# PSUM accumulation order of the SSM output (skip term and state sums on the tensor engine), with a new choice of states forced through a diagonal

A Trainium2 kernel in raw Bass, reviewed for correctness before it was run.

## The reference

~~~python
import numpy as np
import jax
import jax.numpy as jnp
def _softmax(x, axis=-1):
    return jax.nn.softmax(x, axis=axis)
def _gelu(x):
    return jax.nn.gelu(x, approximate=True)
def _silu(x):
    return jax.nn.silu(x)
def _sigmoid(x):
    return jax.nn.sigmoid(x)
def _layernorm(x, axis=-1, eps=1e-05):
    m = jnp.mean(x, axis=axis, keepdims=True)
    v = jnp.var(x, axis=axis, keepdims=True)
    return (x - m) / jnp.sqrt(v + eps)
def _scatter_add(tgt, idx, src, axis=0):
    return tgt.at[idx].add(src)
def _segment_sum(src, seg, n):
    return jax.ops.segment_sum(src, seg, n)
kernel_name = 'mk_cond_seq_d2_seqx_r4_6193a2'
def setup_inputs(seed: int=0):
    np.random.seed(seed)
    _w = jnp.asarray
    def _rec_inputs():
        import jax
        import jax.numpy as jnp
        _rk = jax.random.key(seed)
        x = -0.0002928 + 1 * jax.random.normal(jax.random.fold_in(_rk, 1), (8, 256, 256), jnp.float32)
        _lenS = 256 - jax.random.randint(jax.random.fold_in(_rk, 7), (8,), 0, max(1, 256 // 4) + 1, jnp.int32)
        _lenS2 = 256 - jax.random.randint(jax.random.fold_in(_rk, 8), (8,), 0, max(1, 256 // 4) + 1, jnp.int32)
        cond_1024 = 0.0061147 + 1.02565 * jax.random.normal(jax.random.fold_in(_rk, 11), (8, 256), jnp.float32)
        return (x, cond_1024)
    x, cond_1024 = _rec_inputs()
    def _L0_cond_setup():
        import jax, jax.numpy as jnp
        import numpy as np
        D = 256
        H = 16
        HD = 4 * D
        B, T = (4, 256)
        EPS = 1e-05
        def _layernorm(x, g, b):
            mu = jnp.mean(x, axis=-1, keepdims=True)
            var = jnp.mean(jnp.square(x - mu), axis=-1, keepdims=True)
            return (x - mu) * jax.lax.rsqrt(var + EPS) * g + b
        def _attention(x, Wqkv, Wproj, bproj):
            b, t, c = x.shape
            hd = c // H
            qkv = (x @ Wqkv).reshape(b, t, 3, H, hd).transpose(2, 0, 3, 1, 4)
            q, k, v = (qkv[0], qkv[1], qkv[2])
            scale = hd ** (-0.5)
            scores = jnp.einsum('bhqd,bhkd->bhqk', q, k) * scale
            causal = jnp.tril(jnp.ones((t, t), bool))
            scores = jnp.where(causal, scores, -jnp.inf)
            attn = jax.nn.softmax(scores, axis=-1)
            out = jnp.einsum('bhqk,bhkd->bhqd', attn, v)
            out = out.transpose(0, 2, 1, 3).reshape(b, t, c)
            return out @ Wproj + bproj
        key = jax.random.key(seed)
        ks = jax.random.split(key, 12)
        s = 0.02
        return {'x': jax.random.normal(ks[0], (B, T, D), jnp.float32), 'condition': jax.random.normal(ks[1], (B, D), jnp.float32), 'Wqkv': jax.random.normal(ks[2], (D, 3 * D), jnp.float32) * s, 'Wproj': jax.random.normal(ks[3], (D, D), jnp.float32) * s, 'bproj': jnp.zeros((D,), jnp.float32), 'W1': jax.random.normal(ks[4], (D, HD), jnp.float32) * s, 'b1': jnp.zeros((HD,), jnp.float32), 'W2': jax.random.normal(ks[5], (HD, D), jnp.float32) * s, 'b2': jnp.zeros((D,), jnp.float32), 'g1': jnp.ones((D,), jnp.float32), 'be1': jnp.zeros((D,), jnp.float32), 'g2': jnp.ones((D,), jnp.float32), 'be2': jnp.zeros((D,), jnp.float32), 'Wada': jax.random.normal(ks[6], (D, 6 * D), jnp.float32) * s, 'bada': jax.random.normal(ks[7], (6 * D,), jnp.float32) * s}
    _L0_cond_all = _L0_cond_setup()
    _L0_cond_in = {k: v for k, v in _L0_cond_all.items() if k in ('Wqkv', 'Wproj', 'bproj', 'W1', 'b1', 'W2', 'b2', 'g1', 'be1', 'g2', 'be2', 'Wada', 'bada')}
    del _L0_cond_all
    def _L1_cond_setup():
        import jax, jax.numpy as jnp
        import numpy as np
        B, L, D_MODEL, COND = (2, 512, 256, 256)
        D_STATE, EXPAND = (64, 2)
        D_INNER = EXPAND * D_MODEL
        MLP_H = 2 * D_MODEL
        EPS = 1e-05
        def _adaln(x, c, w, b):
            mod = (c @ w + b)[:, None, :]
            shift, scale, gate = jnp.split(mod, 3, axis=-1)
            mu = jnp.mean(x, axis=-1, keepdims=True)
            var = jnp.var(x, axis=-1, keepdims=True)
            normed = (x - mu) * jax.lax.rsqrt(var + EPS) * (1.0 + scale) + shift
            return (normed, gate)
        def _ssm(h, in_w, xproj_w, dt_bias, A_log, Dskip, out_w):
            xz = h @ in_w
            xs, z = jnp.split(xz, 2, axis=-1)
            xs = jax.nn.silu(xs)
            proj = xs @ xproj_w
            dt = jax.nn.softplus(proj[..., :D_INNER] + dt_bias)
            Bm = proj[..., D_INNER:D_INNER + D_STATE]
            Cm = proj[..., D_INNER + D_STATE:]
            A = -jnp.exp(A_log)
            def step(hst, ins):
                dt_t, B_t, C_t, x_t = ins
                dA = jnp.exp(dt_t[:, :, None] * A)
                hst = hst * dA + (dt_t * x_t)[:, :, None] * B_t[:, None, :]
                y_t = jnp.einsum('bds,bs->bd', hst, C_t)
                return (hst, y_t)
            tm = lambda a: jnp.swapaxes(a, 0, 1)
            h0 = jnp.zeros((h.shape[0], D_INNER, D_STATE), h.dtype)
            _, ys = jax.lax.scan(step, h0, (tm(dt), tm(Bm), tm(Cm), tm(xs)))
            y = jnp.swapaxes(ys, 0, 1) + xs * Dskip
            return y * jax.nn.silu(z) @ out_w
        key = jax.random.key(seed)
        ks = jax.random.split(key, 24)
        p = lambda i, shape, s=0.02: jax.random.normal(ks[i], shape, jnp.float32) * s
        inp = {'x': jax.random.normal(ks[0], (B, L, D_MODEL), jnp.float32), 'c': jax.random.normal(ks[1], (B, COND), jnp.float32), 'adaln_mamba_w': p(2, (COND, 3 * D_MODEL)), 'adaln_mamba_b': jnp.zeros((3 * D_MODEL,), jnp.float32), 'adaln_mlp_w': p(3, (COND, 3 * D_MODEL)), 'adaln_mlp_b': jnp.zeros((3 * D_MODEL,), jnp.float32), 'mlp_w1': p(4, (D_MODEL, MLP_H)), 'mlp_w2': p(5, (D_MODEL, MLP_H)), 'mlp_w3': p(6, (MLP_H, D_MODEL))}
        a_init = jnp.log(jnp.tile(jnp.arange(1, D_STATE + 1, dtype=jnp.float32), (D_INNER, 1)))
        for j, pre in enumerate(['fwd', 'bwd']):
            o = 7 + 6 * j
            inp[f'{pre}_in_w'] = p(o, (D_MODEL, 2 * D_INNER))
            inp[f'{pre}_xproj_w'] = p(o + 1, (D_INNER, D_INNER + 2 * D_STATE))
            inp[f'{pre}_dt_bias'] = jnp.zeros((D_INNER,), jnp.float32)
            inp[f'{pre}_A_log'] = a_init
            inp[f'{pre}_D'] = jnp.ones((D_INNER,), jnp.float32)
            inp[f'{pre}_out_w'] = p(o + 2, (D_INNER, D_MODEL))
        return inp
    _L1_cond_all = _L1_cond_setup()
    _L1_cond_in = {k: v for k, v in _L1_cond_all.items() if k in ('adaln_mamba_w', 'adaln_mamba_b', 'adaln_mlp_w', 'adaln_mlp_b', 'mlp_w1', 'mlp_w2', 'mlp_w3', 'fwd_in_w', 'fwd_xproj_w', 'fwd_dt_bias', 'fwd_A_log', 'fwd_D', 'fwd_out_w', 'bwd_in_w', 'bwd_xproj_w', 'bwd_dt_bias', 'bwd_A_log', 'bwd_D', 'bwd_out_w')}
    del _L1_cond_all
    return {'x': x, 'cond_1024': cond_1024, 'L0_cond_Wqkv': _L0_cond_in['Wqkv'], 'L0_cond_Wproj': _L0_cond_in['Wproj'], 'L0_cond_bproj': _L0_cond_in['bproj'], 'L0_cond_W1': _L0_cond_in['W1'], 'L0_cond_b1': _L0_cond_in['b1'], 'L0_cond_W2': _L0_cond_in['W2'], 'L0_cond_b2': _L0_cond_in['b2'], 'L0_cond_g1': _L0_cond_in['g1'], 'L0_cond_be1': _L0_cond_in['be1'], 'L0_cond_g2': _L0_cond_in['g2'], 'L0_cond_be2': _L0_cond_in['be2'], 'L0_cond_Wada': _L0_cond_in['Wada'], 'L0_cond_bada': _L0_cond_in['bada'], 'L1_cond_adaln_mamba_w': _L1_cond_in['adaln_mamba_w'], 'L1_cond_adaln_mamba_b': _L1_cond_in['adaln_mamba_b'], 'L1_cond_adaln_mlp_w': _L1_cond_in['adaln_mlp_w'], 'L1_cond_adaln_mlp_b': _L1_cond_in['adaln_mlp_b'], 'L1_cond_mlp_w1': _L1_cond_in['mlp_w1'], 'L1_cond_mlp_w2': _L1_cond_in['mlp_w2'], 'L1_cond_mlp_w3': _L1_cond_in['mlp_w3'], 'L1_cond_fwd_in_w': _L1_cond_in['fwd_in_w'], 'L1_cond_fwd_xproj_w': _L1_cond_in['fwd_xproj_w'], 'L1_cond_fwd_dt_bias': _L1_cond_in['fwd_dt_bias'], 'L1_cond_fwd_A_log': _L1_cond_in['fwd_A_log'], 'L1_cond_fwd_D': _L1_cond_in['fwd_D'], 'L1_cond_fwd_out_w': _L1_cond_in['fwd_out_w'], 'L1_cond_bwd_in_w': _L1_cond_in['bwd_in_w'], 'L1_cond_bwd_xproj_w': _L1_cond_in['bwd_xproj_w'], 'L1_cond_bwd_dt_bias': _L1_cond_in['bwd_dt_bias'], 'L1_cond_bwd_A_log': _L1_cond_in['bwd_A_log'], 'L1_cond_bwd_D': _L1_cond_in['bwd_D'], 'L1_cond_bwd_out_w': _L1_cond_in['bwd_out_w']}
def reference(x, cond_1024, L0_cond_Wqkv, L0_cond_Wproj, L0_cond_bproj, L0_cond_W1, L0_cond_b1, L0_cond_W2, L0_cond_b2, L0_cond_g1, L0_cond_be1, L0_cond_g2, L0_cond_be2, L0_cond_Wada, L0_cond_bada, L1_cond_adaln_mamba_w, L1_cond_adaln_mamba_b, L1_cond_adaln_mlp_w, L1_cond_adaln_mlp_b, L1_cond_mlp_w1, L1_cond_mlp_w2, L1_cond_mlp_w3, L1_cond_fwd_in_w, L1_cond_fwd_xproj_w, L1_cond_fwd_dt_bias, L1_cond_fwd_A_log, L1_cond_fwd_D, L1_cond_fwd_out_w, L1_cond_bwd_in_w, L1_cond_bwd_xproj_w, L1_cond_bwd_dt_bias, L1_cond_bwd_A_log, L1_cond_bwd_D, L1_cond_bwd_out_w):
    import jax
    import jax.numpy as jnp
    def _L0_cond_ref(x, condition, Wqkv, Wproj, bproj, W1, b1, W2, b2, g1, be1, g2, be2, Wada, bada):
        import jax, jax.numpy as jnp
        import numpy as np
        D = 256
        H = 16
        HD = 4 * D
        B, T = (4, 256)
        EPS = 1e-05
        def _layernorm(x, g, b):
            mu = jnp.mean(x, axis=-1, keepdims=True)
            var = jnp.mean(jnp.square(x - mu), axis=-1, keepdims=True)
            return (x - mu) * jax.lax.rsqrt(var + EPS) * g + b
        def _attention(x, Wqkv, Wproj, bproj):
            b, t, c = x.shape
            hd = c // H
            qkv = (x @ Wqkv).reshape(b, t, 3, H, hd).transpose(2, 0, 3, 1, 4)
            q, k, v = (qkv[0], qkv[1], qkv[2])
            scale = hd ** (-0.5)
            scores = jnp.einsum('bhqd,bhkd->bhqk', q, k) * scale
            causal = jnp.tril(jnp.ones((t, t), bool))
            scores = jnp.where(causal, scores, -jnp.inf)
            attn = jax.nn.softmax(scores, axis=-1)
            out = jnp.einsum('bhqk,bhkd->bhqd', attn, v)
            out = out.transpose(0, 2, 1, 3).reshape(b, t, c)
            return out @ Wproj + bproj
        mod = jax.nn.silu(condition) @ Wada + bada
        sh_a, sc_a, gt_a, sh_m, sc_m, gt_m = jnp.split(mod, 6, axis=1)
        xn = _layernorm(x, g1, be1)
        xm = xn * (1.0 + sc_a[:, None, :]) + sh_a[:, None, :]
        x = x + gt_a[:, None, :] * _attention(xm, Wqkv, Wproj, bproj)
        xn = _layernorm(x, g2, be2)
        xm = xn * (1.0 + sc_m[:, None, :]) + sh_m[:, None, :]
        h = jax.nn.gelu(xm @ W1 + b1, approximate=False)
        x = x + gt_m[:, None, :] * (h @ W2 + b2)
        return x
    def _L1_cond_ref(x, c, adaln_mamba_w, adaln_mamba_b, adaln_mlp_w, adaln_mlp_b, mlp_w1, mlp_w2, mlp_w3, fwd_in_w, fwd_xproj_w, fwd_dt_bias, fwd_A_log, fwd_D, fwd_out_w, bwd_in_w, bwd_xproj_w, bwd_dt_bias, bwd_A_log, bwd_D, bwd_out_w):
        import jax, jax.numpy as jnp
        import numpy as np
        B, L, D_MODEL, COND = (2, 512, 256, 256)
        D_STATE, EXPAND = (64, 2)
        D_INNER = EXPAND * D_MODEL
        MLP_H = 2 * D_MODEL
        EPS = 1e-05
        def _adaln(x, c, w, b):
            mod = (c @ w + b)[:, None, :]
            shift, scale, gate = jnp.split(mod, 3, axis=-1)
            mu = jnp.mean(x, axis=-1, keepdims=True)
            var = jnp.var(x, axis=-1, keepdims=True)
            normed = (x - mu) * jax.lax.rsqrt(var + EPS) * (1.0 + scale) + shift
            return (normed, gate)
        def _ssm(h, in_w, xproj_w, dt_bias, A_log, Dskip, out_w):
            xz = h @ in_w
            xs, z = jnp.split(xz, 2, axis=-1)
            xs = jax.nn.silu(xs)
            proj = xs @ xproj_w
            dt = jax.nn.softplus(proj[..., :D_INNER] + dt_bias)
            Bm = proj[..., D_INNER:D_INNER + D_STATE]
            Cm = proj[..., D_INNER + D_STATE:]
            A = -jnp.exp(A_log)
            def step(hst, ins):
                dt_t, B_t, C_t, x_t = ins
                dA = jnp.exp(dt_t[:, :, None] * A)
                hst = hst * dA + (dt_t * x_t)[:, :, None] * B_t[:, None, :]
                y_t = jnp.einsum('bds,bs->bd', hst, C_t)
                return (hst, y_t)
            tm = lambda a: jnp.swapaxes(a, 0, 1)
            h0 = jnp.zeros((h.shape[0], D_INNER, D_STATE), h.dtype)
            _, ys = jax.lax.scan(step, h0, (tm(dt), tm(Bm), tm(Cm), tm(xs)))
            y = jnp.swapaxes(ys, 0, 1) + xs * Dskip
            return y * jax.nn.silu(z) @ out_w
        h, gate = _adaln(x, c, adaln_mamba_w, adaln_mamba_b)
        h_fwd = _ssm(h, fwd_in_w, fwd_xproj_w, fwd_dt_bias, fwd_A_log, fwd_D, fwd_out_w)
        h_bwd = jnp.flip(_ssm(jnp.flip(h, 1), bwd_in_w, bwd_xproj_w, bwd_dt_bias, bwd_A_log, bwd_D, bwd_out_w), 1)
        x = x + gate * (h_fwd + h_bwd)
        h, gate = _adaln(x, c, adaln_mlp_w, adaln_mlp_b)
        mlp_out = jax.nn.silu(h @ mlp_w1) * (h @ mlp_w2) @ mlp_w3
        return x + gate * mlp_out
    x = _L0_cond_ref(x, cond_1024, L0_cond_Wqkv, L0_cond_Wproj, L0_cond_bproj, L0_cond_W1, L0_cond_b1, L0_cond_W2, L0_cond_b2, L0_cond_g1, L0_cond_be1, L0_cond_g2, L0_cond_be2, L0_cond_Wada, L0_cond_bada)
    x = _L1_cond_ref(x, cond_1024, L1_cond_adaln_mamba_w, L1_cond_adaln_mamba_b, L1_cond_adaln_mlp_w, L1_cond_adaln_mlp_b, L1_cond_mlp_w1, L1_cond_mlp_w2, L1_cond_mlp_w3, L1_cond_fwd_in_w, L1_cond_fwd_xproj_w, L1_cond_fwd_dt_bias, L1_cond_fwd_A_log, L1_cond_fwd_D, L1_cond_fwd_out_w, L1_cond_bwd_in_w, L1_cond_bwd_xproj_w, L1_cond_bwd_dt_bias, L1_cond_bwd_A_log, L1_cond_bwd_D, L1_cond_bwd_out_w)
    return x
_drawn_inputs = setup_inputs
def setup_inputs(seed=0):
    import zlib
    import numpy as np
    out = dict(_drawn_inputs(seed))
    spreads = {'L0_cond_bproj': (0.0, 0.1),
     'L0_cond_b1': (0.0, 0.1),
     'L0_cond_b2': (0.0, 0.1),
     'L0_cond_g1': (1.0, 0.2),
     'L0_cond_be1': (0.0, 0.1),
     'L0_cond_g2': (1.0, 0.2),
     'L0_cond_be2': (0.0, 0.1),
     'L1_cond_adaln_mamba_b': (0.0, 0.1),
     'L1_cond_adaln_mlp_b': (0.0, 0.1),
     'L1_cond_fwd_dt_bias': (0.0, 0.1),
     'L1_cond_fwd_D': (1.0, 0.2),
     'L1_cond_bwd_dt_bias': (0.0, 0.1),
     'L1_cond_bwd_D': (1.0, 0.2)}
    factors = {}
    for name, (base, spread) in spreads.items():
        noise = np.random.default_rng([zlib.crc32(name.encode()), seed]).standard_normal(out[name].shape)
        drawn = base * np.exp(spread * noise) if base else spread * noise
        out[name] = jnp.asarray(drawn.astype(out[name].dtype))
    for name, factor in factors.items():
        out[name] = (out[name] * factor).astype(out[name].dtype)
    return out
~~~

## The kernel before

This version passed the check below.

Parts that the change does not touch are left out, as marked.

~~~python
import math
import numpy as np
import concourse.bass as bass
from concourse import mybir
from contextlib import ExitStack
class Flow:
    def __init__(self, sem, per, start=0):
        self.sem, self.per, self.start = sem, per, start
    def at(self, rnd, k):
        return rnd * self.per + (self.start + k)
def cond_transformer_mamba_kernel(
    nc, x, columns, rows, A_log, Wqkv, Wproj, W1, W2, Wada, wmamba, wglu, glu_w1, glu_w2, glu_w3,
    f_in, f_xproj, f_out, b_in, b_xproj, b_out, out, gate_rows,
):
    f32, bf16 = mybir.dt.float32, mybir.dt.bfloat16
    ALU, ACT, AX = mybir.AluOpType, mybir.ActivationFunctionType, mybir.AxisListType
    P = 128
    B, T, D = x.shape
    H = 16
    HD = D // H
    HP = 32
    KD = D // P
    NB = T
    NBLK = B
    TT = NB // P
    KF = W1.shape[1] // P
    DI = f_out.shape[0]
    KI = DI // P
    NS = A_log.shape[1] // (2 * KI)
    KG = glu_w1.shape[1] // P
    KQ = H * HP // P
    EPS = 1e-5
    LN_EXP = "natural_log_exp_and_others"
    NEG = -1e30
    NR = 4
    BEHIND = 3
    BY_DIAGONAL = ((1, 3, 22, 23, 24, 25, 26, 27, 61, 63), (1, 3, 55, 57, 59, 61, 63))
    by_pool = lambda d, n: n % 2 == 1 and n in BY_DIAGONAL[d]
    by_act = lambda d, n: sum(not by_pool(d, k) for k in range(n))
    FED = 4
    NT, NU = 4, 2
    NF, LEAD, AHEAD = 4, 3, 2
    LN_ATT, LN_MLP, LN_SSM, LN_GLU = range(4)
    RES_ATT, RES_MLP, RES_GLU = range(3)
    GATE_SSM, GATE_GLU = 0, 1
    LIGHT, HEAVY, LONG, WIDE, AMONG = 1.0, 2.0, 2.0, 3.5, 1.0
    STEPS = dict(norm=6, qkv=11, heads0=21, heads1=37, proj=5, up=12, down=10, ins=12, dts=24, post=10, glu=17)
    ROOM = dict(norm=[HEAVY, LIGHT, HEAVY, HEAVY, LIGHT, LIGHT], qkv=[HEAVY] * 10 + [LIGHT], heads0=[LIGHT] * STEPS["heads0"], heads1=[LIGHT] * STEPS["heads1"],
                proj=[LIGHT, HEAVY, HEAVY, LIGHT, HEAVY], up=[HEAVY] * 8 + [LIGHT, LIGHT, LONG, LIGHT], down=[HEAVY] * 8 + [LIGHT, HEAVY],
                ins=[HEAVY] * 8 + [LIGHT, LIGHT, LONG, LIGHT], dts=[HEAVY] * 12 + [LIGHT] * 3 + [HEAVY] + [WIDE] * 5 + [HEAVY] * 2 + [LIGHT],
                post=[HEAVY, LIGHT, LIGHT] + [HEAVY] * 4 + [LIGHT, HEAVY, LIGHT], glu=[HEAVY] * 4 + [LIGHT, LONG] + [HEAVY] * 4 + [LIGHT] + [HEAVY] * 4 + [LIGHT, HEAVY])
    FIRST_HALF, LAST_HALF, HEADS_BEFORE = 8, (127, 120), 16
    BANK_U, BANK_Y, BANK_P = 0, 4, 6
    def stage(chain, name, *part):
        return [(chain, name, k) for k in range(*(part or (STEPS[name],)))]
    def meanwhile(mine, others):
        steps, done = [], 0
        for k, step in enumerate(mine):
            steps.append(step)
            upto = len(others) * (k + 1) // len(mine)
            steps += others[done:upto]
            done = upto
        return steps
    def order(d, has_prev, has_next):
        if d == 0:
            first = has_next * (stage("first", "norm") + stage("first", "qkv") + stage("first", "heads0") + stage("first", "heads1", 0, HEADS_BEFORE))
            if not has_prev:
                return stage("own", "ins") + stage("own", "dts") + first
            return (stage("own", "ins", 0, 10) + meanwhile(stage("last", "post"), stage("own", "ins", 10, 12))
                    + stage("own", "dts", 0, 2) + meanwhile(stage("own", "dts", 2, 14), stage("last", "norm", 0, 4))
                    + stage("own", "dts", 14, 17) + stage("last", "norm", 4, 5) + stage("own", "dts", 17, 18) + stage("last", "norm", 5, 6)
                    + stage("own", "dts", 18, STEPS["dts"]) + stage("last", "glu") + first)
        if not has_next:
            return stage("last", "post")
        return (stage("first", "heads1", HEADS_BEFORE, STEPS["heads1"]) + stage("last", "post")
                + sum([stage("first", name) for name in ("proj", "norm", "up", "down", "norm", "ins", "dts")], []))
    class Plan:
        def __init__(self, d, has_prev, has_next):
            self.steps = order(d, has_prev, has_next)
            rooms = [self.room(j) for j in range(len(self.steps))]
            self.behind = [[] for i in range(2 * NS)]
            start = 2 if d == 1 and has_next else FIRST_HALF
            end = LAST_HALF[d]
            rest = sum(r for r, step in zip(rooms, self.steps) if step[1][:5] != "heads")
            heads = sum(step[1][:5] == "heads" for step in self.steps) + 1
            at, scale = float(start), (end - start - heads) / rest
            for j, step in enumerate(self.steps):
                if step[1][:5] == "heads":
                    i = math.ceil(at)
                    at = i + 1
                else:
                    i = int(at)
                    at += rooms[j] * scale
                self.behind[i].append(j)
        def state_after(self, step):
            j = self.steps.index(step)
            return min(next(i for i in range(2 * NS) if j in self.behind[i]) // 2 + FED + 1, NS)
        def room(self, j):
            chain, name, k = self.steps[j]
            if 0 < j and self.steps[j - 1][0] != chain and j + 1 < len(self.steps) and self.steps[j + 1][0] != chain:
                return AMONG
            return ROOM[name][k]
    def interleave(state, chains, plan, before=None):
        for i in range(2 * NS):
            state(i // 2, i % 2)
            for j in plan.behind[i]:
                if before:
                    before(j)
                next(chains[plan.steps[j][0]])
    x_tiles = x.rearrange("b (h p) d -> p (b h) d", p=P)
    out_tiles = out.rearrange("b (h p) d -> p (b h) d", p=P)
    ctx = ExitStack()
    with ctx:
        def sb(name, shape, dt=f32):
            return ctx.enter_context(nc.sbuf_tensor(name, shape, dt))
        def sem(name):
            return ctx.enter_context(nc.semaphore(name))
        def flow(name, per=1, start=0):
            return Flow(sem(name), per, start)
        wq = sb("wq", [P, KD, H, HP])
        wk = sb("wk", [P, KD, H, HP])
        wv = sb("wv", [P, KD, D])
        wproj = sb("wproj", [P, KD, D])
        w1 = sb("w1", [P, KD, KF * P])
        w2 = sb("w2", [P, KF, D])
        w_in = [sb(f"w_in{d}", [P, KD, 2 * DI]) for d in range(2)]
        w_xp = [sb(f"w_xp{d}", [P, KI, DI + 2 * NS]) for d in range(2)]
        w_out = [sb(f"w_out{d}", [P, KI, D]) for d in range(2)]
        wg1 = sb("wg1", [P, KD, KG * P])
        wg2 = sb("wg2", [P, KD, KG * P])
        wg3 = sb("wg3", [P, KG, D])
        col_in = sb("col_in", [P, columns.shape[1]])
        cols = [0]
        def column(*shape):
            at, n = cols[0], int(np.prod(shape))
            cols[0] += n
            part = col_in[:, at:at + n]
            return part if len(shape) == 1 else part.rearrange("p (a b) -> p a b", b=shape[1])
        cond_col = column(KD, B)
        mod_bias = column(8, KD)
        ln_g, ln_b = column(2, KD), column(2, KD)
        b1_col = column(KF)
        dtb_col, D_col = column(2, KI), column(2, KI)
        A = sb("A", [P, 2, KI, NS])
        ident = sb("ident", [P, P])
        ident_b = sb("ident_b", [P, P], bf16)
        causal_b = sb("causal_b", [P, P], bf16)
        ones = sb("ones", [NS + 1, P])
        ones_row, ones_bias = ones[0:1, :], ones[NS:NS + 1, :]
        zeros = sb("zeros", [P, KI])
        skip_diag = sb("skip_diag", [P, 2, KI, P])
        mod_scale = sb("mod_scale", [P, 4, KD, B])
        mod_shift = sb("mod_shift", [P, 4, KD, B])
        gate_l0 = sb("gate_l0", [P, 2, D])
        gate_l1 = sb("gate_l1", [P, 2, D])
        x_att, x_ssm, x_glu = (sb(f"x_{n}", [P, TT, D]) for n in ("att", "ssm", "glu"))
        hT = sb("hT", [P, KD, NB])
        hT_ssm = sb("hT_ssm", [P, KD, NB])
        stats = sb("stats", [P, TT, 6])
        mv = sb("mv", [P, TT, 2])
        rstd = sb("rstd", [P, TT])
        neg_mean, offset = sb("neg_mean", [P, TT]), sb("offset", [P, TT])
# ... lines 163 to 176 left out
        BT = sb("BT", [P, 2, TT, NS])
# ... lines 178 to 183 left out
        c_dram = nc.dram_tensor("c_dram", [2, NS, NB], f32, kind="Internal").ap()
# ... lines 185 to 200 left out
        ps = ctx.enter_context(nc.psum_tensor("ps", [P, 8, 2 * NB], f32))
# ... lines 202 to 219 left out
        NH = (4, 2)
        NG = H // NH[0] + H // NH[1]
# ... lines 222 to 243 left out
        def _(sp):
# ... lines 245 to 309 left out
            write_rows(0, 0)
            period(0, False, True)
            with sp.Fori(1, NBLK - 1) as b:
                period(b, True, True)
            period(NBLK - 1, True, False)
            store(NBLK - 1)
            sp.wait_ge(out_done.sem, out_done.at(NBLK - 1, 16))
        N_ATT, N_QKV, N_MODS, N_MLP, N_SSM, N_LATE = 16 * 2, 16 * 2, 16 * 4, 16 * 4, 16 * 3, 16 * 7
# ... lines 318 to 321 left out
        def r_known(p, n):
            return p * NS + n if isinstance(p, int) and p == 0 else NS
        @block.gpsimd
        def _(pool):
# ... lines 326 to 359 left out
            def scan_pass(p, d, last):
                for n in range(NS):
                    if n % 2 == 1 and n + NF < NS:
                        forcing(p, d, n + NF)
                    elif n % 2 == 1 and not last:
                        forcing(p + 1, 1 - d, n + NF - NS)
                    times_C(p, n)
            for n in range(1, NF, 2):
                forcing(0, 0, n)
            for d in range(2):
                scan_pass(d, d, False)
            with pool.Fori(1, NBLK - 1) as b:
                for d in range(2):
                    scan_pass(b * 2 + d, d, False)
            for d in range(2):
                scan_pass(2 * (NBLK - 1) + d, d, d == 1)
        @block.scalar
        def _(act):
# ... lines 378 to 402 left out
            def heads(b, ti):
                keys = P * (ti + 1)
                for i in range(4 * len(groups(ti)) + 5):
                    if i % 4 == 3 and i // 4 < len(groups(ti)):
                        g = groups(ti)[i // 4]
                        act.wait_ge(max_ready.sem, max_ready.at(b, g + 1))
# ... lines 409 to 424 left out
            def prepare(p, d):
# ... lines 426 to 432 left out
                for i in range(STEPS["dts"]):
                    if i % 2 == 1 and 7 <= i < 7 + 2 * KI:
                        m = (i - 7) // 2
                        act.wait_ge(dt_mm.sem, dt_mm.at(p, m + 1))
# ... lines 437 to 471 left out
            def forcing(p, d, n):
# ... lines 473 to 480 left out
                for j in range(TT):
                    if n in BY_DIAGONAL[d]:
                        done = act.activation(uBT[:, n % NF, j, 0:P], ident[:, :], ACT.Copy, scale=BT[:, d, j, n:n + 1])
                for j in range(0 if n in BY_DIAGONAL[d] else TT - n % 2):
                    done = act.activation(uBT[:, n % NF, j, :], uT[:, d, j * DI:(j + 1) * DI], ACT.Copy, scale=BT[:, d, j, n:n + 1])
                done.then_inc(uBT_ready.sem, 1)
            def decays(p, d, n, e):
                lo, hi = (1, NB) if d == 0 else (0, NB - 1)
                edge = 0 if d == 0 else NB - 1
                if n == 0 and e == 0:
                    act.wait_ge(dt_ready.sem, dt_ready.at(p, 1))
                if r_known(p, n) >= NT:
                    act.wait_ge(scan_done.sem, scan_done.at(p * NS + n, (2 if n < NT else e + 1) - 2 * NT))
                if n < NT and e == 0:
                    act.activation(dA[:, n, :, edge], zeros[:, :], ACT.Copy)
                for c in range(2 * e, 2 * e + 2):
# ... lines 497 to 511 left out
            def period(b, has_prev, has_next):
# ... lines 513 to 523 left out
                plan = Plan(0, has_prev, has_next)
                scan_pass(b, 0, forward, plan, False)
                plan = Plan(1, has_prev, has_next)
                backwards = dict(first=backward(), last=last(b, 0))
# ... lines 528 to 539 left out
            for n in range(AHEAD):
                for e in range(2):
                    decays(0, 0, n, e)
            period(0, False, True)
            with act.Fori(1, NBLK - 1) as b:
                period(b, True, True)
            period(NBLK - 1, True, False)
            for _ in post(2 * NBLK - 1):
                pass
# ... lines 549 to 551 left out
        def _(dve):
# ... lines 553 to 643 left out
            def heads(b, ti):
                keys, nk, nh, mine = P * (ti + 1), ti + 1, NH[ti], groups(ti)
                for i in range(4 * len(mine) + 5):
                    if i % 4 == 3 and 1 <= i // 4 < 1 + len(mine):
                        j = i // 4 - 1
                        g, first_c = mine[j], j // 4 * nh
# ... lines 650 to 653 left out
                        dve.tensor_tensor(o_sb[:, ti, :].rearrange("p (a c e) -> p a c e", c=4, e=HD)[:, first_c:first_c + nh, j % 4, :],
                                          heads_out[:, :, 0:HD], rsum[:, 0:nh].unsqueeze(2).to_broadcast([P, nh, HD]), ALU.mult).then_inc(o_raw.sem, 1)
                    if i % 4 == 1 and 1 <= i // 4 < 1 + len(mine):
                        g = mine[i // 4 - 1]
                        dve.wait_ge(probsT_mm.sem, probsT_mm.at(b, g + 1))
                        if g >= 1:
                            dve.wait_ge(pv_mm.sem, pv_mm.at(b, g))
                        dve.tensor_copy(probsT[:, :], ps[:, BANK_P + g % 2, :]).then_inc(probsT_ready.sem, 1)
                    if i % 4 == 1 and i // 4 < len(mine):
                        g = mine[i // 4]
                        dve.wait_ge(score_mm.sem, score_mm.at(b, g + 1))
                        if g >= 1:
                            dve.wait_ge(probs_ready.sem, probs_ready.at(b, heads_until(g)))
                        dve.tensor_reduce(nmax[:, 0:nh], ps[:, BANK_P + g % 2, :].rearrange("p (e t) -> p e t", t=keys),
                                          AX.X, ALU.max, negate=True).then_inc(max_ready.sem, 1)
                    yield
            def project(b):
# ... lines 671 to 770 left out
            def state_of(p, d, very_first):
                way = slice(None) if d == 0 else slice(None, None, -1)
                def state(n, e):
                    r = p * NS + n
                    if n == BEHIND and e == 1 and not very_first:
                        gate_y(p - 1, 1 - d)
                    dve.wait_ge(y_mm.sem, y_mm.at(r, e + 1 - 2 * NR))
# ... lines 778 to 783 left out
            def period(b, has_prev, has_next):
# ... lines 785 to 798 left out
                backwards = dict(first=backward(), last=last(b, 0))
                interleave(state_of(2 * b + 1, 1, False), backwards, plan)
            for i, _ in enumerate(layer0(0)):
                if i == 0:
# ... lines 803 to 808 left out
            for _ in prepare(0, 0):
                pass
            period(0, False, True)
            with dve.Fori(1, NBLK - 1) as b:
                period(b, True, True)
            period(NBLK - 1, True, False)
            gate_y(2 * NBLK - 1, 1)
            for _ in post(NBLK - 1, 1):
# ... lines 817 to 820 left out
        def _(pe):
# ... lines 822 to 831 left out
            def other_modulations():
# ... lines 833 to 837 left out
                for i, (w, cn, col) in enumerate(((wada, 1, 2), (wada, 1, 5), (wada1[0], 0, 2), (wada1[1], 0, 2))):
                    o = ps[0:B, 1 + i // 2, (i % 2) * D:(i % 2 + 1) * D]
                    for k in range(KD):
                        pe.matmul(o, conds[cn][:, k, :], w[:, k, col * D:(col + 1) * D], start=(k == 0), stop=False)
                        yield
                    last = pe.matmul(o, ones_row[:, 0:B], gate_bias[:, i, :], start=False, stop=True)
                last.then_inc(mods_mm, 1)
                yield
# ... lines 846 to 864 left out
            def to_tokens(bank, j, act_T, w, ks, kn, bias=None):
                o = ps[:, bank, j * D:(j + 1) * D]
                if bias is not None and ks[0] == 0:
                    pe.matmul(o, ones_bias, bias, start=True, stop=False)
                for k in ks:
                    last = pe.matmul(o, act_T[:, k, j * P:(j + 1) * P], w[:, k, :], start=(k == 0 and bias is None), stop=(k == kn - 1))
                return last
            def norm(b, s):
# ... lines 873 to 894 left out
            def heads(b, ti):
                keys, nk, nh, mine = P * (ti + 1), ti + 1, NH[ti], groups(ti)
                for i in range(4 * len(mine) + 5):
                    if i % 4 == 2 and 1 <= i // 4 < 1 + len(mine):
                        j = i // 4 - 1
                        g = mine[j]
# ... lines 901 to 906 left out
                        last.then_inc(pv_mm.sem, 1)
                    if i % 4 == 0 and 1 <= i // 4 < 1 + len(mine):
                        g = mine[i // 4 - 1]
                        pe.wait_ge(probs_ready.sem, probs_ready.at(b, heads_until(g + 1)))
# ... lines 911 to 914 left out
                        last.then_inc(probsT_mm.sem, 1)
                    if i % 4 == 0 and i // 4 < len(mine):
                        j = i // 4
                        g = mine[j]
# ... lines 919 to 924 left out
                        for e in range(nh):
                            pe.matmul(ps[:, BANK_P + g % 2, e * keys + ti * P:e * keys + (ti + 1) * P], ident_b[:, :], causal_b[:, :],
                                      start=(e == 0), stop=False, skip_group_check=True)
                        for e in range(nh):
                            c = j // 4 * nh + e
                            last = pe.matmul(ps[:, BANK_P + g % 2, e * keys:(e + 1) * keys], qT[rows, c, ti * P:(ti + 1) * P], kT[rows, c, 0:keys],
                                             start=False, stop=(e == nh - 1), skip_group_check=True)
                        last.then_inc(score_mm.sem, 1)
                    yield
# ... lines 934 to 961 left out
                    yield
            def prepare(p, d, b):
                for i in range(STEPS["ins"]):
                    if i == 0:
                        pe.wait_ge(hT_ready[LN_SSM].sem, hT_ready[LN_SSM].at(b, 1))
                    if i < KI:
                        if i >= 2:
                            pe.wait_ge(in_raw.sem, in_raw.at(p, i - 1))
                        product(i, lambda k: w_in[d][:, k, i * P:(i + 1) * P], hT_ssm, range(KD), KD).then_inc(in_mm.sem, 1)
                    elif i < KI + TT * KD:
                        j, k = (i - KI) // KD, (i - KI) % KD
                        if k == 0:
                            pe.wait_ge(in_raw.sem, in_raw.at(p, KI - 1 + j))
                        last = pe.matmul(ps[:, BANK_P + j, :], hT_ssm[:, k, j * P:(j + 1) * P], w_in[d][:, k, DI:2 * DI],
                                         start=(k == 0), stop=(k == KD - 1))
                        if k == KD - 1:
                            last.then_inc(in_mm.sem, 1)
                    yield
                for i in range(STEPS["dts"]):
                    if i == 0:
                        pe.wait_ge(in_ready.sem, in_ready.at(p, 1))
                    if i < 2:
                        for k in range(i * 2, i * 2 + 2):
                            last = pe.matmul(ps[0:NS, BANK_P, 0:NB], w_xp[d][:, k, DI + NS:DI + 2 * NS], xsT[:, k, :],
                                             start=(k == 0), stop=(k == KI - 1))
                        if i == 1:
                            last.then_inc(c_mm.sem, 1)
                    elif i < 4:
                        j = i - 2
                        for k in range(KI):
                            last = pe.matmul(ps[:, BANK_P + 1, j * NS:(j + 1) * NS], xsT[:, k, j * P:(j + 1) * P], w_xp[d][:, k, DI:DI + NS],
                                             start=(k == 0), stop=(k == KI - 1))
                        if i == 3:
                            last.then_inc(BT_mm.sem, 1)
                    elif i < 4 + 2 * KI:
                        m = (i - 4) // 2
                        if i == 4:
                            pe.wait_ge(c_ready.sem, c_ready.at(p, 1))
                        if i == 6:
                            pe.wait_ge(BT_ready.sem, BT_ready.at(p, 1))
                        if i >= 8 and i % 2 == 0:
                            pe.wait_ge(pre_ready.sem, pre_ready.at(p, m - 1))
                        last = product(m, lambda k: w_xp[d][:, k, m * P:(m + 1) * P], xsT, range(i % 2 * 2, i % 2 * 2 + 2), KI)
                        if i % 2 == 1:
                            last.then_inc(dt_mm.sem, 1)
                    if i == 21:
                        pe.wait_ge(u_ready.sem, u_ready.at(p, 1))
                        for j in range(TT):
                            for c in range(KI):
                                last = pe.transpose(ps[:, BANK_P + j, c * P:(c + 1) * P], pre[:, c, j * P:(j + 1) * P], ident[:, :])
                        last.then_inc(uT_mm.sem, 1)
                    if i == 23:
                        pe.wait_ge(uT_ready.sem, uT_ready.at(p, 1))
                    yield
            def post(b, d):
                for i in range(STEPS["post"]):
                    if i == 0:
                        pe.wait_ge(g_ready.sem, g_ready.at(2 * b + d, 1))
                        for c in range(KI):
                            for j in range(TT):
                                o = c % 2 * NB + j * P
                                last = pe.transpose(ps[:, BANK_P + c // 2, o:o + P], g_tok[:, j, c * P:(c + 1) * P], ident[:, :])
                        last.then_inc(gT_mm.sem, 1)
                    if 3 <= i < 7:
                        if i == 3:
                            pe.wait_ge(gT_ready.sem, gT_ready.at(2 * b + d, 1))
                        last = to_tokens(BANK_P, (i - 3) // 2, gT, w_out[d], range((i - 3) % 2 * 2, (i - 3) % 2 * 2 + 2), KI)
                        if i == 6:
                            last.then_inc(post_mm.sem, 1)
                    if i == STEPS["post"] - 1:
                        pe.wait_ge(post_done.sem, post_done.at(2 * b + d, 1))
                    yield
            def glu(b):
                for i in range(STEPS["glu"]):
                    if i == 0:
                        pe.wait_ge(hT_ready[LN_GLU].sem, hT_ready[LN_GLU].at(b, 1))
                    if i < KG:
                        if i >= 2:
                            pe.wait_ge(glu_raw.sem, glu_raw.at(b, i - 1))
                        product(i, lambda k: wg1[:, k, i * P:(i + 1) * P], hT, range(KD), KD).then_inc(glu_mm.sem, 1)
                    if 6 <= i < 6 + KG:
                        m = i - 6
                        if m < 2:
                            pe.wait_ge(glu_raw.sem, glu_raw.at(b, KG - 1 + m))
                        else:
                            pe.wait_ge(glu_ready.sem, glu_ready.at(b, m - 1))
                        product(m, lambda k: wg2[:, k, m * P:(m + 1) * P], hT, range(KD), KD).then_inc(glu_mm.sem, 1)
                    if 11 <= i < 15:
                        if i == 11:
                            pe.wait_ge(glu_ready.sem, glu_ready.at(b, KG))
                        last = to_tokens(BANK_P, (i - 11) // 2, gT, wg3, range((i - 11) % 2 * 2, (i - 11) % 2 * 2 + 2), KG)
                        if i == 14:
                            last.then_inc(res_mm[RES_GLU].sem, 1)
                    yield
            def layer0(b):
                yield from norm(b, LN_ATT)
                yield from qkv(b)
                yield from heads(b, 0)
                yield from heads(b, 1)
                yield from project(b)
                yield from norm(b, LN_MLP)
                yield from up(b)
                yield from down(b)
                yield from norm(b, LN_SSM)
            def close(b):
                yield from norm(b, LN_GLU)
                yield from glu(b)
            def force(p, d, n, e):
                r = p * NS + n
                if e == 0:
                    if not by_pool(d, n):
                        pe.wait_ge(uBT_ready.sem, uBT_ready.at(p, by_act(d, n + 1)))
                    if n % 2 == 1:
                        pe.wait_ge(uBT_pooled.sem, uBT_pooled.at(p, n // 2 + 1))
                if r_known(p, n) >= NU:
                    pe.wait_ge(scan_done.sem, scan_done.at(r, e + 1 - 2 * NU))
                for c in range(2 * e, 2 * e + 2):
                    for j in range(TT):
                        o = c % 2 * NB + j * P
                        to = ps[:, BANK_U + (2 * n + e) % (2 * NU), o:o + P]
                        if n in BY_DIAGONAL[d]:
                            last = pe.matmul(to, uT[:, d, j * DI + c * P:j * DI + (c + 1) * P], uBT[:, n % NF, j, 0:P], start=True, stop=True)
                        else:
                            last = pe.transpose(to, uBT[:, n % NF, j, c * P:(c + 1) * P], ident[:, :])
                last.then_inc(uB_ready.sem, 1)
            def add_skip(d, j):
                for c in range(KI):
                    pe.matmul(ps[:, BANK_Y + j, c * P:(c + 1) * P], xsT[:, c, j * P:(j + 1) * P], skip_diag[:, d, c, :],
                              start=False, stop=False, skip_group_check=True)
            def sum_state(r, n, e):
                if e == 0:
                    pe.wait_ge(hC_ready.sem, hC_ready.at(r, 1))
                for c in range(2 * e, 2 * e + 2):
                    for j in range(TT):
                        last = pe.matmul(ps[:, BANK_Y + j, c * P:(c + 1) * P], hst[:, n % NR, c, j * P:(j + 1) * P], ident[:, :],
                                         start=(n == 0 and c == 0), stop=(n == NS - 1), is_transpose=True, skip_group_check=True)
                last.then_inc(y_mm.sem, 1)
            def state_of(p, d, very_first, very_last):
                def state(n, e):
                    if n + 1 < NS:
                        force(p, d, n + 1, e)
                    elif not very_last:
                        force(p + 1, 1 - d, 0, e)
                    if n == BEHIND and e == 0:
                        pe.wait_ge(g_ready.sem, g_ready.at(p, 0))
                    if n >= BEHIND:
                        sum_state(p * NS + n - BEHIND, n - BEHIND, e)
                    elif not very_first:
                        sum_state(p * NS + n - BEHIND, NS + n - BEHIND, e)
                    if (n, e) in ((BEHIND, 1), (BEHIND + 1, 0)):
                        add_skip(d, 1 - e)
                return state
            def period(b, has_prev, has_next):
                l0 = layer0(b + 1) if has_next else None
                def own():
                    yield from prepare(2 * b + 1, 1, b)
                def last(b, d):
                    yield from post(b, d)
                    if d == 1:
                        yield from close(b)
                def backward():
                    yield from l0
                    yield from prepare(2 * b + 2, 0, b + 1)
                def free(d, plan):
                    p = 2 * b + d
                    def before(j):
                        if plan.steps[j] == ("last", "post", 0) and d == 0:
                            pe.wait_ge(in_raw.sem, in_raw.at(p + 1, KI + TT))
                        if plan.steps[j] == ("last", "post", 0) and d == 1 and has_next:
                            pe.wait_ge(o_raw.sem, o_raw.at(b + 1, NG))
                        if plan.steps[j] == ("last", "norm", 4):
                            pe.wait_ge(pre_ready.sem, pre_ready.at(p + 1, KI))
                        if plan.steps[j] == ("own", "dts", 21) and has_prev:
                            pe.wait_ge(hT_ready[LN_GLU].sem, hT_ready[LN_GLU].at(b - 1, 1))
                    return before
                forward = dict(first=l0, own=own(), last=last(b - 1, 1))
                plan = Plan(0, has_prev, has_next)
                interleave(state_of(2 * b, 0, not has_prev, False), forward, plan, free(0, plan))
                plan = Plan(1, has_prev, has_next)
                backwards = dict(first=backward(), last=last(b, 0))
                interleave(state_of(2 * b + 1, 1, False, not has_next), backwards, plan, free(1, plan))
            others = other_modulations()
            for i, _ in enumerate(layer0(0)):
                if i == STEPS["norm"] - 1:
                    pe.wait_ge(qkv_in, N_QKV)
                    pe.wait_ge(wqk_ready, 2)
                if heads_at <= i < heads_at + STEPS["heads0"]:
                    next(others, None)
                if i == proj_at - 1:
                    pe.wait_ge(mlp_in, N_MLP)
            pe.wait_ge(ssm_in, N_SSM)
            for _ in prepare(0, 0, 0):
                pass
            pe.wait_ge(rows_ready, 1)
            pe.wait_ge(mods_ready, 1)
            pe.wait_ge(skip_ready, 2 * KI)
            pe.wait_ge(late_in, N_LATE)
            for e in range(2):
                force(0, 0, 0, e)
            period(0, False, True)
            with pe.Fori(1, NBLK - 1) as b:
                period(b, True, True)
            period(NBLK - 1, True, False)
            for n in range(NS - BEHIND, NS):
                for e in range(2):
                    sum_state((2 * NBLK - 1) * NS + n, n, e)
            for _ in post(NBLK - 1, 1):
                pass
            for _ in close(NBLK - 1):
                pass
_MATRICES = ['L0_cond_Wqkv', 'L0_cond_Wproj', 'L0_cond_W1', 'L0_cond_W2', 'L0_cond_Wada', 'L1_cond_adaln_mamba_w',
             'L1_cond_adaln_mlp_w', 'L1_cond_mlp_w1', 'L1_cond_mlp_w2', 'L1_cond_mlp_w3',
             'L1_cond_fwd_in_w', 'L1_cond_fwd_xproj_w', 'L1_cond_fwd_out_w',
             'L1_cond_bwd_in_w', 'L1_cond_bwd_xproj_w', 'L1_cond_bwd_out_w']
def kernel(**inputs):
    import numpy as _np
    import concourse.bacc as _bacc
    from concourse import mybir as _mybir
    from concourse.bass_utils import run_bass_kernel_spmd as _run
    get = lambda name: _np.asarray(inputs[name])
    P, D = 128, 256
    third = lambda name, i: get(name)[i * D:(i + 1) * D]
    by_channel = lambda a: a.reshape(-1, P).T
    l0, l1, mamba, glu = 'L0_cond_', 'L1_cond_', 'L1_cond_adaln_mamba_b', 'L1_cond_adaln_mlp_b'
    shifts = [third(l0 + 'bada', i) for i in (0, 1, 3, 4)] + [third(mamba, 0), third(mamba, 1), third(glu, 0), third(glu, 1)]
    cond = get('cond_1024')
    columns = _np.concatenate(
        [cond[:, k * P:(k + 1) * P].T for k in range(D // P)] + [by_channel(a) for a in shifts + [
            get(l0 + 'g1'), get(l0 + 'g2'), get(l0 + 'be1'), get(l0 + 'be2'), get(l0 + 'b1'),
            get(l1 + 'fwd_dt_bias'), get(l1 + 'bwd_dt_bias'), get(l1 + 'fwd_D'), get(l1 + 'bwd_D')]], axis=1)
    rows = _np.concatenate([third(l0 + 'bada', 2), third(l0 + 'bada', 5), third(mamba, 2), third(glu, 2),
                            get(l0 + 'bproj'), get(l0 + 'b2')])[None, :]
    A_log = _np.concatenate([get(l1 + n + 'A_log')[k * P:(k + 1) * P] for n in ('fwd_', 'bwd_') for k in range(4)], axis=1)
    nc = _bacc.Bacc("TRN2", target_bir_lowering=False, num_devices=1)
    arrays, args = {}, []
    for name, a in [('x', get('x')), ('columns', columns), ('rows', rows), ('A_log', A_log)] + [(n, get(n)) for n in _MATRICES]:
        a = _np.ascontiguousarray(a)
        arrays[f"in_{name}_dram"] = a
        args.append(nc.dram_tensor(f"in_{name}_dram", a.shape, _mybir.dt.from_np(a.dtype), kind="ExternalInput").ap())
    args.append(nc.dram_tensor("out_0_dram", get('x').shape, _mybir.dt.float32, kind="ExternalOutput").ap())
    args.append(nc.dram_tensor("gate_rows_dram", (cond.shape[0], 4 * D), _mybir.dt.float32, kind="Internal").ap())
    cond_transformer_mamba_kernel(nc, *args)
    r = _run(nc, [arrays], core_ids=[0])
    return r.results[0]["out_0_dram"]
~~~

## The change

The change lets the skip product `xsT` × `skip_diag` open the accumulation of the SSM output in the backward pass, so that it runs before any state is summed. In the forward pass the first state still opens the banks and the skip product follows in two parts. An explicit `begins` argument now decides which matmul carries `start`, in place of the test `n == 0`. The sets in `BY_DIAGONAL` are chosen again to move forcing work among the Activation, Pool and tensor engines.

~~~diff
--- before.py
+++ after.py
@@ -33,9 +33,9 @@
     LN_EXP = "natural_log_exp_and_others"
     NEG = -1e30
     NR = 4
     BEHIND = 3
-    BY_DIAGONAL = ((1, 3, 22, 23, 24, 25, 26, 27, 61, 63), (1, 3, 55, 57, 59, 61, 63))
+    BY_DIAGONAL = ((24, 25, 26, 27, 28, 29, 61, 63), (1, 3, 55, 57, 59))
     by_pool = lambda d, n: n % 2 == 1 and n in BY_DIAGONAL[d]
     by_act = lambda d, n: sum(not by_pool(d, k) for k in range(n))
     FED = 4
     NT, NU = 4, 2
@@ -1083,19 +1083,19 @@
                             last = pe.matmul(to, uT[:, d, j * DI + c * P:j * DI + (c + 1) * P], uBT[:, n % NF, j, 0:P], start=True, stop=True)
                         else:
                             last = pe.transpose(to, uBT[:, n % NF, j, c * P:(c + 1) * P], ident[:, :])
                 last.then_inc(uB_ready.sem, 1)
-            def add_skip(d, j):
+            def skip_term(d, j, begins):
                 for c in range(KI):
                     pe.matmul(ps[:, BANK_Y + j, c * P:(c + 1) * P], xsT[:, c, j * P:(j + 1) * P], skip_diag[:, d, c, :],
-                              start=False, stop=False, skip_group_check=True)
-            def sum_state(r, n, e):
+                              start=(begins and c == 0), stop=False, skip_group_check=True)
+            def sum_state(r, n, e, begins=False):
                 if e == 0:
                     pe.wait_ge(hC_ready.sem, hC_ready.at(r, 1))
                 for c in range(2 * e, 2 * e + 2):
                     for j in range(TT):
                         last = pe.matmul(ps[:, BANK_Y + j, c * P:(c + 1) * P], hst[:, n % NR, c, j * P:(j + 1) * P], ident[:, :],
-                                         start=(n == 0 and c == 0), stop=(n == NS - 1), is_transpose=True, skip_group_check=True)
+                                         start=(begins and c == 0), stop=(n == NS - 1), is_transpose=True, skip_group_check=True)
                 last.then_inc(y_mm.sem, 1)
             def state_of(p, d, very_first, very_last):
                 def state(n, e):
                     if n + 1 < NS:
@@ -1103,14 +1103,17 @@
                     elif not very_last:
                         force(p + 1, 1 - d, 0, e)
                     if n == BEHIND and e == 0:
                         pe.wait_ge(g_ready.sem, g_ready.at(p, 0))
+                        if d == 1:
+                            for j in range(TT):
+                                skip_term(d, j, True)
                     if n >= BEHIND:
-                        sum_state(p * NS + n - BEHIND, n - BEHIND, e)
+                        sum_state(p * NS + n - BEHIND, n - BEHIND, e, d == 0 and n == BEHIND)
+                    if d == 0 and (n, e) in ((BEHIND, 1), (BEHIND + 1, 0)):
+                        skip_term(d, 1 - e, False)
                     elif not very_first:
                         sum_state(p * NS + n - BEHIND, NS + n - BEHIND, e)
-                    if (n, e) in ((BEHIND, 1), (BEHIND + 1, 0)):
-                        add_skip(d, 1 - e)
                 return state
             def period(b, has_prev, has_next):
                 l0 = layer0(b + 1) if has_next else None
                 def own():
~~~

## The check

The check is the build for the chip, then a run in the instruction-level simulator with its race detector on. The run must end, and the outputs must be finite and agree with the reference within bounds. The ways it can end:

A. it passes
B. a data race: two accesses to the same memory (SBUF, PSUM or DRAM) that nothing orders, a PSUM bank conflict among them
C. a semaphore race: a wait that different increments can meet, or an increment or clear that is not ordered with a wait and can change what the wait sees
D. deadlock or hang: instructions wait on each other for ever, whether the build finds the cycle, the simulator stops, or the run times out
E. NaN or inf turns up in an output or on the way
F. wrong values: finite, but they differ from the reference by more than the check allows
G. a read of memory that was never written or still holds another tile's data, or an access out of bounds
H. the build refuses the kernel: no space, an operand or instruction that the hardware rules do not allow, or a check of the builder such as low-precision accumulation
I. the chip stops the program with an error

## The review, before the run

**`start` flags.** Bank `BANK_Y + j` holds all four channel blocks of token tile j.
- For d = 0, `sum_state(..., d == 0 and n == BEHIND)` sets `start` only at c = 0, once per bank. Blocks c = 1..3 then find clear bits and overwrite. At e = 1, c is 2 and 3, so nothing is cleared again.
- For d = 1, `skip_term(d, j, True)` opens each bank at c = 0, and the state transposes accumulate after it. The PSUM page of the Trainium skill says `first_mm` clears the bits of the whole bank, which this order respects.
- The opening write comes after `pe.wait_ge(g_ready.sem, g_ready.at(p, 0))`, so the previous output has been read. Safe.

**`xsT` for the earlier skip.** In the backward pass the product moves from (3,1) and (4,0) to (3,0). PE already waited on `in_ready` in `prepare`, and reading earlier only widens the margin before the next overwrite. Safe.

**`BY_DIAGONAL`.** PE, `by_pool`, `by_act` and the Activation code all read the same tuple, so counts follow it. For d = 0, states 1 and 3 now take the full `uT` product instead of the diagonal. Pool must therefore wait for `uT` in lines not shown. Some doubt remains, but other odd states already used that path.

**Branch structure in `state`, the least trusted place.** Before, `elif not very_first` belonged to `if n >= BEHIND`, so it ran only for n = 0, 1, 2, the tail of the previous pass. Now `if d == 0 and (n, e) in (...)` stands between them, and the `elif` belongs to that test. For n ≥ 3, whenever `very_first` is false and that test is false too, PE runs `sum_state(p * NS + n - BEHIND, n - BEHIND, e, ...)` and then also `sum_state(p * NS + n - BEHIND, NS + n - BEHIND, e)`. Since NS = 64 is a multiple of NR = 4, the second call reads the same `hst` slot, waits on the same `hC_ready` value, adds the state again and increments `y_mm` again.

**Trip by trip.**
- Pass 0 has `very_first` true, so no duplicates occur. With its tail summed at n = 0..2 of pass 1, `y_mm` stands at 136, the primed 8 and two increments per state as the waits imply.
- Pass 1, (3,0): the first sum of r = 64, half 0, brings 137. The duplicate brings 138.
- Pass 1, (3,1): half 1 brings 139 and its duplicate 140.

**The consumer.** DVE, before refilling slot `n % NR`, does `dve.wait_ge(y_mm.sem, y_mm.at(r, e + 1 - 2 * NR))`.
- At r = 68, e = 0, this is 2·68 + 8 + 1 − 8 = 137. That is met by the first sum, while the duplicate still has to read `hst` slot 0, blocks 0 and 1. Nothing orders that read before the DVE write.
- At r = 68, e = 1, it is 138. The duplicate of half 0 meets it, so DVE may overwrite blocks 2 and 3 before PE has summed them even once.
- `force(p, d, 4, e)` is issued before these sums, so `uB_ready` does not hold DVE back.

The surplus grows to 122 by the end of pass 1, and later `y_mm` waits are then far too loose. Any reader of the Y banks that relies on `y_mm` would also be released early.

**Deadlock.** Extra increments only release `wait_ge` sooner, and the duplicate's own wait is already satisfied. No new hang.

**Semaphore race.** Apart from the primed 8, `y_mm` is raised only by PE, in order, so this is a count fault rather than competing increments.

**Values.** Even without the race, pass 1 would give skip + 2·(states 0..60) + states 61..63, which is wrong. The race detector should stop at `hst` in pass 1 first, before any output is compared.

**Build.** Slot indices stay in range through `% NR`, and `skip_group_check=True` silences group checks. Nothing to refuse.

Chances: A 2%, B 82%, C 4%, D 3%, E 1%, F 6%, G 1%, H 1%, I 0%.

Forecast: B

## The result

The version failed with a data race.

~~~text
RaceCondition: Single-core race (core 0)
WRITE(hst) without proper synchronization with prior op READ(hst) which is PE instruction #1619, but this WRITE is only synchronized with PE instructions through #1612.
Prior Instruction I-16272 :  PE Matmult out=[dt.float32@ps_set+2432:[[4096, 128], [1, 128]]] in=[dt.float32@ident_set:[[128, 128], [1, 128]], dt.float32@hst_set+768:[[4096, 128], [1, 128]]] start_tensor_calc=False stop_tensor_calc=False is_transpose=True tile_size=(128, 128) tile_position=(0, 0) 
Current Instruction I-9842 : DVE TensorScalarPtr wait:S[uB_ready]>=138 out=[dt.float32@hst_set+1023:[[4096, 128], [-1, 512]]] in=[dt.float32@dA_set+1023:[[4096, 128], [-1, 512]], 0, dt.float32@ps_set+1023:[[4096, 128], [-1, 512]]] op0=AluOpType.mult reverse0=False op1=AluOpType.add reverse1=False apply_transpose=False is_tensor_scalar_addr=False is_scalar_tensor_tensor=True is_tensor_tensor_scan=True negate_second_output=False  update:S[scan_done]++1
~~~

## The repair

A later version passed the same check. Against the failing version:

~~~diff
--- before.py
+++ after.py
@@ -1103,22 +1103,22 @@
                     elif not very_last:
                         force(p + 1, 1 - d, 0, e)
                     if n == BEHIND and e == 0:
                         pe.wait_ge(g_ready.sem, g_ready.at(p, 0))
                         if d == 1:
                             for j in range(TT):
                                 skip_term(d, j, True)
                     if n >= BEHIND:
                         sum_state(p * NS + n - BEHIND, n - BEHIND, e, d == 0 and n == BEHIND)
+                    elif not very_first:
+                        sum_state(p * NS + n - BEHIND, NS + n - BEHIND, e)
                     if d == 0 and (n, e) in ((BEHIND, 1), (BEHIND + 1, 0)):
                         skip_term(d, 1 - e, False)
-                    elif not very_first:
-                        sum_state(p * NS + n - BEHIND, NS + n - BEHIND, e)
                 return state
             def period(b, has_prev, has_next):
                 l0 = layer0(b + 1) if has_next else None
                 def own():
                     yield from prepare(2 * b + 1, 1, b)
                 def last(b, d):
                     yield from post(b, d)
                     if d == 1:
                         yield from close(b)
~~~

## Why

The fault is the place of two new lines inside `state` on PE. `if d == 0 and (n, e) in ((BEHIND, 1), (BEHIND + 1, 0)):` stands between `if n >= BEHIND:` and `elif not very_first:`. The `elif` used to be the tail case for n = 0, 1, 2. It now belongs to the skip test, so in every pass where `very_first` is false it also runs for n ≥ 3 wherever that test is false. There `sum_state` runs twice on one half state. NS = 64 is a multiple of NR = 4, so both calls read the same `hst` slot, and both raise `y_mm`.

Pass 0 has `very_first` true and adds no duplicates. Its 61 states summed in place give 122 increments on top of the primed 8, and its tail, summed at n = 0..2 of pass 1, brings `y_mm` to 136. In pass 1 at (3,0), the sum of r = 64, half 0, makes 137 and the duplicate makes 138. PE has not yet reached half 1.

The write in the message can be placed:
- It runs backwards from `hst_set+1023` over 512 elements, which is slot 0, channel blocks 2 and 3, in a d = 1 pass.
- Two `uB_ready` increments per state give 138 = 2·68 + 2, so it is r = 68, half 1, n = 4 of pass 1.
- Its wait `y_mm.at(r, e + 1 - 2 * NR)` is 136 + 8 + 2 − 8 = 138, which the duplicate of half 0 has already met.

The last PE event that DVE is ordered with is therefore the `uB_ready` increment. It comes from `force(p, d, n + 1, e)` in PE's state (3,1), and that call precedes the sums of half 1.

If that increment sits on PE instruction #1612, the sum of half 1 is #1613 to #1616 and the duplicate is #1617 to #1620. The third of the duplicate, #1619, has c = 3, j = 0. The message agrees: it reads `hst_set+768` and writes `ps_set+2432`, which is bank 4 plus 384. This numbering is counted from the code, with one number per matmul; the tool does not print it. By it, the first sum's reads after #1612 are unordered too, but the message names only one read.

Half 0 of the same slot has a different cover, also counted from the code. Pass 1 starts its steps at half state 2 with step 16 of `heads1`. Step 20 falls behind PE's (3,0), after the duplicate, and raises `probsT_mm`. DVE's step 21, behind (3,1), waits for it before state (4,0). This is consistent with half 1 being the one reported.

The repair puts `elif not very_first:` directly under `if n >= BEHIND:` and leaves the skip test as a separate `if`. Each half state is then summed once, `y_mm` rises by two per state, and 138 again means that half 1 of r = 64 has been read. This is a cure: it adds no wait, and it restores the count on which the existing wait depends. It also removes the double addition.

The new `BY_DIAGONAL`, the `begins` argument and the skip product that opens the banks in the backward pass all stay in the version that passed. They have nothing to do with the failure.

The evidence does not show what values the failing version would have produced. By the code, states 0 to 60 of pass 1 would be added twice if no slot were overwritten early (not run).

## On a chip

It would do harm on a chip as well. The overview page of the Trainium skill says that engines run in parallel and synchronise only through semaphores, and here the `y_mm` count lets DVE overwrite `hst` before PE has read it. By the code alone, the duplicate calls also add a second read of the slot into the Y banks for most states, whatever the timing; no chip run is shown.

## The review in hindsight

The deciding step was asking which `if` the `elif` now belongs to, then counting `y_mm` to 138 at (3,0) and holding that against DVE's wait for r = 68, half 1. The tool's write is that one, and the remark that `force(p, d, 4, e)` is issued before the sums explains why `uB_ready >= 138` did not help.

One statement was too strong. For r = 68, e = 0 the review says "Nothing orders that read before the DVE write." It looked only at `y_mm` and `uB_ready`. The steps interleaved with the states also synchronise the two engines. In pass 1, DVE's `heads1` step 21 has `dve.wait_ge(probsT_mm.sem, probsT_mm.at(b, g + 1))`, and PE raises that in step 20, behind (3,0) and after the duplicate. `Plan` with `start = 2` shows this placement. The first exposed half is therefore half 1, which the review also named.

## What to carry to other kernels

When a statement with its own `if` is moved into an `if`/`elif` chain, work out again which test each `elif` now belongs to, for every value of the loop index. A call made twice that raises a counting semaphore does more than repeat its work: it can let later waits on that count pass early. Before calling two accesses unordered, look at the waits of the work interleaved between them as well as the waits on the buffer's own semaphores.
